# A change to a kernel

A Trainium2 kernel in raw Bass. Each change is traced through the code before it is run; then its result is given, and at the end why.

## The kernel

This version passes the check below. Parts that the changes do not touch are left out, as marked.

~~~python
import math
from collections import namedtuple
from contextlib import ExitStack
import concourse.bass as bass
from concourse import mybir
F32, BF16, U32, F32R = mybir.dt.float32, mybir.dt.bfloat16, mybir.dt.uint32, mybir.dt.float32r
ALU, ACT, AX = mybir.AluOpType, mybir.ActivationFunctionType, mybir.AxisListType
P = 128
B, S, E = 8, 1024, 256
H, D = 16, 16
VD = 2 * D
VC = VD
VO = VD + 1
EC = E // P
# ... lines 15 to 18 left out
SB = S // P
# ... lines 20 to 25 left out
CNT = -(-S // CW)
ZL = 2 * P
NE, NG, INTER, NSH = 16, 4, 128, 2
NX = NE + NSH
EPG = NE // NG
TT = 2 * P
# ... lines 32 to 35 left out
class Chain:
    def __init__(self, eng, sem, per_turn=0):
        self.eng, self.sem, self.per, self.base, self.n = eng, sem, per_turn, 0, 0
    def turn(self, g):
        assert self.n in (0, self.per), (self.n, self.per)
        self.base, self.n = g * self.per, 0
# ... lines 42 to 49 left out
def at(ap, g):
    one = ap[g:g + 1] if isinstance(g, int) else ap[bass.ds(g, 1)]
# ... lines 52 to 74 left out
class Mem:
    def __init__(self, nc, ctx, tag):
        self.nc, self.ctx, self.tag, self.own = nc, ctx, tag, []
    def sb(self, name, shape, dt=F32):
        return self.ctx.enter_context(self.nc.sbuf_tensor(f"{self.tag}_{name}", shape, dt))
    def ps(self, name, shape=(P, 512)):
        return self.ctx.enter_context(self.nc.psum_tensor(f"{self.tag}_{name}", list(shape), F32))
    def sem(self, name):
        self.own.append(self.nc.semaphore(f"{self.tag}_{name}").__enter__())
# ... lines 84 to 90 left out
    def sb(self, name, shape, dt=F32):
        t = self.nc.alloc_sbuf_tensor_at(f"{self.tag}_{name}", shape, dt, offset=self.offset)
        self.offset += -(-math.prod(shape[1:]) * 4 // 32) * 32
        return t
# ... lines 95 to 113 left out
    for one in own:
# ... lines 115 to 124 left out
def prepare(nc, ctx, I, C, total):
# ... lines 126 to 175 left out
    def round_qk(act):
        act.wait_ge(C["s_qkv"], 32)
        nc.scalar.activation(C["wqk"][:].bitcast(F32R), qkf[:], ACT.Copy).then_inc(rounded, 1)
    def round_v(act):
        act.wait_ge(centre, 3)
        nc.scalar.activation(C["wv"][:].bitcast(F32R), vf[:], ACT.Copy).then_inc(rounded, 1)
# ... lines 182 to 185 left out
    def fill_z(act, ready):
        act.wait_ge(vec, FILTERS)
        act.wait_ge(z_clear, 1)
        for k in range(K):
            act.activation(C["z"][:, :, P - 1 - k], C["filt"][:, :, k], ACT.Copy).then_inc(ready, 1)
# ... lines 191 to 239 left out
def expert_weights(I, C):
    w = []
    for n, (we, ws) in enumerate((("We1", "ws1"), ("We3", "ws3"))):
        for c in range(EC):
            col = (n * EC + c) * INTER
            w.append((C["xw"][:, :, col:col + INTER], I[we].rearrange("e (c p) n -> c p e n", p=P)[c], C["s_moe"]))
            w.append((C["sw"][:, :, col:col + INTER], I[ws].rearrange("(c p) (x n) -> c p x n", p=P, x=NSH)[c], C["s_moe"]))
    col = 2 * EC * INTER
    w += [(C["xw"][:, :, col:col + E], I["We2"].rearrange("e p n -> p e n"), C["s_moe"]),
          (C["sw"][:, :, col:col + E], I["ws2"].rearrange("(x p) n -> p x n", p=P), C["s_moe"]),
          (C["xw"][:, :, col + E:col + 2 * E], I["be2"].partition_broadcast(P), C["s_moe"]),
# ... lines 251 to 260 left out
def project(nc, ctx, I, C, pre, tp, x_in, parts, values):
# ... lines 262 to 273 left out
    TQ = 4
    TW = EC * FF // TQ
# ... lines 276 to 285 left out
    xg = x_in.rearrange("(g t p) e -> g p t e", p=P, t=GT)
# ... lines 287 to 297 left out
    def sync(sp, between):
        for g, more in enumerate(pre.sync):
            sp.dma_start(x[:, g], xg[g]).then_inc(x_loaded[g], 16)
            more(sp)
        for g in range(G):
            if g + 2 < G:
                sp.wait_ge(xn_ready, g + 1)
                sp.dma_start(x[:, g % 2], xg[g + 2]).then_inc(x_loaded[g % 2], 16)
# ... lines 306 to 316 left out
    def gpsimd(pool):
# ... lines 318 to 323 left out
        def ternary(n, q):
            w, exact = (C[k][:].rearrange("p c n -> p (c n)")[:, q * TW:(q + 1) * TW] for k in (("w1t", "w1r"), ("w2t", "w2r"))[n])
            done = Chain(pool, tern_steps)
            done.n = 5 * (n * TQ + q)
# ... lines 328 to 332 left out
        for g in range(G):
# ... lines 334 to 338 left out
            if TERN_AT <= g < TERN_AT + 2 * TQ:
                ternary((g - TERN_AT) // TQ, (g - TERN_AT) % TQ)
        pool.wait_ge(rstd_ready, G)
    def vector(v):
        st = Chain(v, stat, 2 * GT)
        def statistics(g):
            st.turn(g)
# ... lines 346 to 391 left out
    def scalar(act):
        round_qk, round_v, exponentials, fill_z = pre.scalar
        round_qk(act)
        def xt_copy(g):
            if g >= 2:
                act.wait_ge(v_ready, (g - 1) * GT)
            for c in range(EC):
                act.wait_ge(tp_ready, g * EC + c + 1)
                act.activation(xh[:, g % 2, c].bitcast(F32R), tp[c][:], ACT.Copy).then_inc(xh_ready, 1)
        def high_of(k):
# ... lines 402 to 404 left out
            act.activation(pt[:, k % NQ, 0], qk[k % 4][:], ACT.Copy).then_inc(hi_ready, 1)
        def mid_of(k):
            act.wait_ge(qk_split, k + 1)
            act.activation(pt[:, k % NQ, 1], rest[:, k % 4], ACT.Copy).then_inc(mid_ready, 1)
        def values_of(g, t):
# ... lines 410 to 412 left out
            act.activation(vs[:, g % 2, :, t, 0:VC - 1], vp[t % 2][:].rearrange("p (h v) -> p h v", h=H)[:, :, 0:VC - 1],
                           ACT.Copy).then_inc(v_copied, 1)
# ... lines 415 to 480 left out
def attend(nc, keep, first, I, C, parts, values, heads):
# ... lines 482 to 504 left out
    for before, step in ((2, ("rows", 0)), (3, ("turn", 1)), (27, ("turn", 0))):
        RING.insert(before, step)
# ... lines 507 to 511 left out
    def ring_step(t, k):
        kind, n = RING[k]
        pair = {"max": t + 2, "rows": t + 1, "turn": t - n}[kind]
# ... lines 515 to 523 left out
    with ExitStack() as ctx:
# ... lines 525 to 589 left out
        def tensor(pe):
# ... lines 591 to 594 left out
            def up_to(keys, row, w):
                return bass.AP(keys.tensor, keys.offset, (keys.ap[0], (w // 2 - P + VC + row, 2), (1, w // 2)))
# ... lines 597 to 620 left out
            def turn_sums(t, x):
                k = RING_NO["turn", t, x]
# ... lines 623 to 672 left out
        def scalar(act):
            def copy_o(t, x):
                act.wait_ge(pv_done, t * NGR + SUMS[x])
                if t:
                    act.wait_ge(ring_read, RING_NO["turn", t - 1, x] + 1)
                act.activation(ot[:, x], op[:], ACT.Copy).then_inc(o_copied, 1)
# ... lines 679 to 691 left out
        def gpsimd(pool, between):
            done = Chain(pool, summed)
            steps, mc = Chain(pool, scaled), Chain(pool, mp_steps, 3)
            def max_parts(t):
                mc.turn(t)
# ... lines 697 to 703 left out
            def add_up(t, x):
                k = 2 * t + x
                pool.wait_ge(ring_read, RING_NO["turn", t, x] + 1)
# ... lines 707 to 752 left out
        def vector(v):
# ... lines 754 to 780 left out
            def norm(t, x):
                k, no = 2 * t + x, RING_NO["turn", t, x]
                nch.turn(k)
# ... lines 784 to 786 left out
                if k:
                    v.wait_ge(ring_read, RING_NO["turn", t - 1 + x, 1 - x] + 1)
# ... lines 789 to 811 left out
class Power:
    def __init__(self, C, before, asked, told):
        self.asked, self.told, self.C, self.before = asked, told, C, before
    def request(self, ins):
        ins.then_inc(self.asked, 1)
    def receive(self, v, k):
        v.wait_ge(self.told, self.before + k + 1)
# ... lines 819 to 821 left out
    def serve(self, nc, pool, var, rstd, k):
        pool.wait_ge(self.asked, self.before + k + 1)
# ... lines 824 to 829 left out
def turn_order():
# ... lines 831 to 834 left out
    before = {one: n for n, one in enumerate(order)}
# ... lines 836 to 838 left out
    return order, before, last
def merge_and_ffn(nc, ctx, early, I, C, heads, x_in, x_out, batch_stored):
# ... lines 841 to 851 left out
    tp, hp, ya, yo = ([m.ps(f"{n}{i}") for i in range(2)] for n in ("tp", "hp", "ya", "yo"))
    h_loaded, x_loaded, x_stored = m.sems("h_loaded", 2), m.sems("x_loaded", 2), m.sems("x_stored", 2)
    (own_steps, tp_ready, tp_copied, ya_ready, ya_scale, ya_read, x1_ready, x1_scale, xn_ready,
     xl_ready, hid_ready, gelu_done, lo_ready, yo_ready, yo_read, y_scale, yf_ready, out_ready) = (m.sem(n) for n in (
        "own_steps", "tp_ready", "tp_copied", "ya_ready", "ya_scale", "ya_read", "x1_ready", "x1_scale",
        "xn_ready", "xl_ready", "hid_ready", "gelu_done", "lo_ready", "yo_ready", "yo_read", "y_scale", "yf_ready", "out_ready"))
    power = Power(C, 0, C["var_ready"], C["rstd_ready"])
    chunks, before, last = turn_order()
    def turned(g, c):
        return before[g, c] + 1
    w1r, w2r = C["w1r"], C["w2r"]
    xg = x_in.rearrange("(g t p) e -> g p t e", p=P, t=GT)
# ... lines 864 to 867 left out
    def load_x(sp, g):
        sp.dma_start(xs[:, g % 2], at(xg, g)).then_inc(x_loaded[g % 2], 16)
# ... lines 870 to 905 left out
    def tensor(pe, conv_part):
# ... lines 907 to 946 left out
        def down(g, t):
            if g and t % 2 == 0:
                pe.wait_ge(yo_read, 2 * (g - 1) + t // 2 + 1)
            for n in range(FM):
                if t == 0:
                    pe.wait_ge(lo_ready, g * FM + n + 1)
                for part in (ht, hl):
                    ins = nc.tensor.matmul(yo[t // 2][:, t % 2 * E:(t % 2 + 1) * E], part[:, n, t * P:(t + 1) * P].bitcast(F32R),
                                           w2r[:, n].bitcast(F32R), start=(n == 0 and part is ht), stop=(n == FM - 1 and part is hl))
            ins.then_inc(yo_ready, 1)
# ... lines 957 to 977 left out
    def scalar(act, conv_part):
        def merge_in(g, c):
            act.wait_ge(tp_ready, turned(g, c))
            act.activation(mt[:, c], tp[c % 2][:], ACT.Copy).then_inc(tp_copied, 1)
        def x_group(g):
            for c in range(EC):
                act.wait_ge(tp_ready, turned(g, HC + c))
                act.activation(xt[:, g % 2, c].bitcast(F32R), tp[c % 2][:], ACT.Copy).then_inc(tp_copied, 1)
        def scaled(dst, src, n, t):
            return act.activation(dst, src, ACT.Identity, bias=nmr[:, n, t:t + 1], scale=rstd[:, n, t:t + 1])
# ... lines 988 to 1007 left out
        def gelu(g, n):
# ... lines 1009 to 1011 left out
            act.activation(hf[:, n], hp[n % 2][:], ACT.Gelu, bias=C["b1"][:, n:n + 1])
            act.activation(ht[:, n].bitcast(F32R), hp[n % 2][:], ACT.Gelu, bias=C["b1"][:, n:n + 1]).then_inc(gelu_done, 1)
# ... lines 1014 to 1038 left out
    def vector(v, conv_part):
# ... lines 1040 to 1064 left out
        def finish_stats(g):
            if g:
                v.wait_ge(yf_ready, g)
            for n in range(2):
                v.wait_ge(yo_ready, g * GT + 2 * n + 2)
                v.tensor_tensor(yb[:, 2 * n:2 * n + 2], yo[n][:].rearrange("p (t e) -> p t e", t=2),
# ... lines 1071 to 1110 left out
    return Stage(m, sync, gpsimd, tensor, scalar, vector, (load_first, load_next, (tp, ya, hp, yo), merged, rows_stored))
# ... lines 1112 to 1188 left out
def conv_turns():
    order = []
    for b in range(-2, B):
        for n in range(CNT):
            if b >= 0 and 3 <= n < 6:
                order.append(("c", b, 0, n - 3))
            if b + 2 < B and n in (6, 7):
                order.append(("x", b + 2, 0, n - 6))
            if b >= 0 and n >= 7:
                order.append(("c", b, 1, n - 7))
        if b >= 0:
            order.append(("c", b, 1, 2))
# ... lines 1201 to 1205 left out
def convolve(nc, ctx, I, C, x_in, x_out, low, merge_ends, banks, merged, rows_stored):
    XC = CNT * CW + 2 * PAD
    XB = 4
# ... lines 1209 to 1220 left out
    bias, bias_h, bias_t = (xs[0:2, 2, 2 * n:2 * n + 2].rearrange("p t e -> p (t e)") for n in range(3))
    band, cw2, cb2 = m.sb("band", [P, H, CW]), m.sb("cw2", [P, EC, E]), m.sb("cb2", [P, E])
    sg, glu, cs = m.sb("sg", [P, 2, E]), m.sb("glu", [P, 2, CNT, E]), m.sb("cs", [P, EC, CNT, P])
    yb, ct = late.sb("yb", [P, SB, E]), late.sb("ct", [P, EC, CNT * CW])
    assert m.offset <= C["xw_at"] and late.offset <= merge_ends
    tp, gp, cv, yo = banks
    x_loaded, x_stored = m.sems("x_loaded", XB), m.sems("x_stored", XB)
    w1_loaded, band_loaded, w2_loaded = m.sem("w1_loaded"), m.sem("band_loaded"), m.sem("w2_loaded")
    (pads, w1_round, w1_rest, bias_steps, in_steps, out_steps, in_scale, out_scale, xn_ready, x_turned, xh_ready, xl_ready,
     gate_ready, sig_done, glu_done, cv_ready, cv_copied, c_turned, ct_ready, yo_ready, yo_read, yn_ready, out_ready) = (m.sem(n) for n in (
         "pads", "w1_round", "w1_rest", "bias_steps", "in_steps", "out_steps", "in_scale", "out_scale", "xn_ready", "x_turned", "xh_ready",
         "xl_ready", "gate_ready", "sig_done", "glu_done", "cv_ready", "cv_copied", "c_turned", "ct_ready", "yo_ready",
# ... lines 1233 to 1238 left out
    xg = x_in.rearrange("(b t p) e -> b p t e", p=P, t=SB)
    og = x_out.rearrange("(b t p) e -> b p t e", p=P, t=SB)
    def sync(sp):
        def load(b):
            for g in range(2 * b, 2 * b + 2):
                rows_stored(sp, g)
            sp.dma_start(xs[:, b % XB], xg[b]).then_inc(x_loaded[b % XB], 16)
        def first():
# ... lines 1247 to 1249 left out
            for r in range(2):
                sp.dma_start(bias[r:r + 1].rearrange("o (n p) -> o n p", p=P), I["cb1"].rearrange("p n -> n p").unsqueeze(0),
# ... lines 1252 to 1276 left out
    def tensor(pe):
# ... lines 1278 to 1321 left out
        def mixed(b, t):
# ... lines 1323 to 1325 left out
            for c in range(EC):
                ins = nc.tensor.matmul(yo[t // 2 % 2][:, t % 2 * E:(t % 2 + 1) * E], ct[:, c, t * P:(t + 1) * P],
                                       cw2[:, c], start=(c == 0), stop=(c == EC - 1))
            ins.then_inc(yo_ready, 1)
# ... lines 1330 to 1366 left out
    def scalar(act):
        def scaled(dst, src, n, t):
            return act.activation(dst, src, ACT.Identity, bias=nmr[:, n, t:t + 1], scale=rstd[:, n, t:t + 1])
# ... lines 1370 to 1377 left out
        def round_x(b, h, c):
# ... lines 1379 to 1382 left out
            act.activation(xh[:, c, PAD + h * GN:PAD + (h + 1) * GN].bitcast(F32R), tp[k % 2][:], ACT.Copy).then_inc(xh_ready, 1)
        def sigmoid(b, n):
# ... lines 1385 to 1388 left out
            act.activation(sg[:, k % 2], gp[k % 2][:, E:2 * E], ACT.Sigmoid).then_inc(sig_done, 1)
        def copy_filtered(b, g):
# ... lines 1391 to 1395 left out
            act.activation(cs[0:CW, c, :, first * D:end * D].rearrange("p i (s d) -> p s i d", d=D),
                           cv[k % 2][0:CW, 0:(end - first) * CNT * D].rearrange("p (s i d) -> p s i d", s=end - first, i=CNT),
                           ACT.Copy).then_inc(cv_copied, 1)
        def copy_turned(b, c, q):
            k = place["c", b, c, q]
            act.wait_ge(c_turned, nth[order[k]] + 1)
            if b and c == 0 and q == 0:
                act.wait_ge(yo_ready, b * SB)
            act.activation(ct[:, c, q * TP * CW:(q + 1) * TP * CW], tp[k % 2][:, 0:TP * CW], ACT.Copy).then_inc(ct_ready, 1)
# ... lines 1405 to 1409 left out
        def ffn_part(g, n):
            if g == G - 2 and n == FM - 1:
                act.wait_ge(w1_loaded, 48)
                act.activation(cw1h[:].bitcast(F32R), cw1[:], ACT.Copy).then_inc(w1_round, 1)
                act.activation(bias_h.bitcast(F32R), bias, ACT.Copy).then_inc(w1_round, 1)
# ... lines 1415 to 1447 left out
    def vector(v):
# ... lines 1449 to 1474 left out
        def gated(b, n):
            k = b * CNT + n
            v.wait_ge(sig_done, k + 1)
            if b >= 2 and n == 0:
                v.wait_ge(cv_ready, (b - 1) * NGR)
            v.tensor_tensor(glu[:, b % 2, n], gp[k % 2][:, 0:E], sg[:, k % 2], ALU.mult).then_inc(glu_done, 1)
        def add_bias(b, n):
            v.wait_ge(yo_ready, b * SB + 2 * n + 2)
            if b and n == 0:
                v.wait_ge(out_ready, 2 * b)
            v.tensor_tensor(yb[:, 2 * n:2 * n + 2], yo[n % 2][:].rearrange("p (t e) -> p t e", t=2),
# ... lines 1486 to 1491 left out
        def ffn_part(g, n):
# ... lines 1493 to 1501 left out
            if g == G - 2 and n == FM - 1:
# ... lines 1503 to 1507 left out
                v.scalar_tensor_tensor(out=bias_t, in0=bias_h, scalar=-2.0, in1=bias, op0=ALU.mult, op1=ALU.add)\
# ... lines 1509 to 1519 left out
        def rest(ffn_stats, ffn_scales, ffn_finish):
            for b in range(-1, B + 1):
                for n in range(CNT):
                    if 0 <= b + 1 < B:
                        if b == -1 and n == 0:
                            ffn_stats()
                        gated(b + 1, n)
# ... lines 1527 to 1541 left out
                        scales(1, asked["out", b - 1], out_scale)
                    if b + 2 < B and n == 4:
                        scales(0, asked["in", b + 2], in_scale)
                    if b >= 1 and n in (6, 7):
                        finish(b - 1, n - 6)
                    if b + 2 < B and n in (6, 7):
                        rest_x(b + 2, 0, n - 6)
                if 0 <= b < B:
                    add_bias(b, 0)
                    add_bias(b, 1)
                if b + 2 < B:
                    for c in range(EC):
                        rest_x(b + 2, 1, c)
                if 0 <= b < B:
                    add_bias(b, 2)
                    add_bias(b, 3)
        return ffn_part, rest
    return Stage(m, sync, gpsimd, tensor, scalar, vector, None)
def experts(nc, I, C, x_in, x_out):
    NT2 = (2 * B * S + NE * (TT - 1)) // TT
    REG = B * S + TT
    DUMP = NE * REG
    LEAST = 2 * B * S // TT
    NDUMP = NT2 - LEAST
    SPARE = DUMP - LEAST * TT
    TQ = TT // P
    XB = 4
# ... lines 1569 to 1574 stand in the diff
    outs = nc.dram_tensor("moe_outs", (2 * B * S + XB * TT, E), F32, kind="Internal").ap()
    with ExitStack() as ctx:
        m = Mem(nc, ctx, "moe")
        sh = m.sb("sh", [P, G, GT, E])
        work = m.sb("work", [P, 2 * GT * E + XN * 2 * GT * RW + 2 * EC * GN + 4 * GN])
        class Cut:
            def __init__(self, mem, start=0):
                self.mem, self.col = mem, start
            def take(self, dims, **sizes):
                n = math.prod(sizes.values())
                self.col += n
                assert self.col <= self.mem.shape[1]
                return self.mem[:, self.col - n:self.col].rearrange(f"p ({dims}) -> p {dims}", **sizes)
        first = Cut(work)
# ... lines 1589 to 1598 stand in the diff
        stats, mv, var, rstd = m.sb("stats", [P, GT, 6]), m.sb("mv", [P, GT, 2]), m.sb("var", [P, GT]), m.sb("rstd", [P, 2, GT])
        nmr = m.sb("nmr", [P, 2, GT])
        lg, ex, sc = m.sb("lg", [P, GT, NE]), m.sb("ex", [P, 2, GT, NE]), m.sb("sc", [P, GT, NE])
        mx, sm = m.sb("mx", [P, GT]), m.sb("sm", [P, GT])
        pairs, gs = m.sb("pairs", [P, GT * NG, 6]), m.sb("gs", [P, GT, NG])
        g1, g2, gr = m.sb("g1", [P, GT, NG, NG]), m.sb("g2", [P, GT, NG, NG]), m.sb("gr", [P, GT, NG])
        pen = m.sb("pen", [P, GT, NG])
        best, eq = m.sb("best", [P, GT]), m.sb("eq", [P, GT, NE])
        pick, prod = m.sb("pick", [P, 2, 2, GT, NE]), m.sb("prod", [P, 2, GT, NE])
        sel = m.sb("sel", [P, GT, NE], BF16)
        pos, base = m.sb("pos", [P, GT, NE]), m.sb("base", [P, NE])
        gate_w = m.sb("gate_w", [P, XB, TQ])
        slot_f, slot = m.sb("slot_f", [P, 2 * GT]), m.sb("slot", [P, G, 2 * GT], U32)
        rev, number, first_row = m.sb("rev", [P, NE]), m.sb("number", [P, NE]), m.sb("first_row", [P, NE])
        upper, ones_b, lower = m.sb("upper", [P, P], BF16), m.sb("ones_b", [P, P], BF16), m.sb("lower", [P, NE, NE])
        steps, tile_no = m.sb("steps", [P, B * S // TT]), m.sb("tile_no", [P, 1])
        n_of, over = m.sb("n_of", [P, NE]), hh[:, 0].rearrange("p (e n) -> p e n", e=NE)
        tri, ends, starts = m.sb("tri", [P, NE, NE]), m.sb("ends", [P, NE]), m.sb("starts", [P, NE])
# ... lines 1617 to 1627 stand in the diff
        (consts, own_steps, scale_ready, xn_ready, tp_ready, xt_ready, lg_ready, lg_shift, exp_done, weighed, sel_ready, cum_ready, slots_ready,
         h1_ready, h3_ready, silu_done, h_done, y_ready, sh_ready, zeros_stored, tab_ready, tabt_ready, rows_ready, w13_ready,
         xgt_ready, tx_ready, hx_ready, sx_done, gx_done, yx_ready, yo_ready, ids_set, ids_ready, yn_ready, out_ready) = (m.sem(n) for n in (
            "consts", "own_steps", "scale_ready", "xn_ready", "tp_ready", "xt_ready", "lg_ready", "lg_shift", "exp_done", "weighed", "sel_ready",
            "cum_ready", "slots_ready", "h1_ready", "h3_ready", "silu_done", "h_done", "y_ready", "sh_ready", "zeros_stored",
            "tab_ready", "tabt_ready", "rows_ready", "w13_ready", "xgt_ready", "tx_ready", "hx_ready", "sx_done", "gx_done",
            "yx_ready", "yo_ready", "ids_set", "ids_ready", "yn_ready", "out_ready"))
        power = Power(C, 3 * G, C["var_ready"], C["rstd_ready"])
        xw, sw = C["xw"], C["sw"]
        NC = 14
        xg_in = x_in.rearrange("(g t p) e -> g p t e", p=P, t=GT)
        yin = outs[0:2 * B * S].rearrange("(g t p k) e -> g p t k e", p=P, t=GT, k=2)
        og = x_out.rearrange("(g t p) e -> g p t e", p=P, t=GT)
        block = ctx.enter_context(nc.Block())
        @block.sync
        def _(sp):
            def tile_rows(first):
                return rows[bass.ds(first, TT)].rearrange("(p t) e -> p (t e)", t=TQ)
            def load_tile(i):
                if i >= XB:
                    sp.wait_ge(tx_ready, i - XB + 1)
                    sp.wait_ge(ids_ready, i - XB + 1)
                    sp.wait_ge(weights_kept, i - XB + 1)
                first = sp.value_load(tab_i[0:1, 0, i:i + 1], min_val=0, max_val=DUMP + (NDUMP - 1) * TT)
                sp.dma_start(xg[:, i % XB].rearrange("p t e -> p (t e)"), tile_rows(first)).then_inc(xg_loaded[i % XB], 16)
            for g in range(2):
                sp.dma_start(xs[:, g], at(xg_in, g)).then_inc(x_loaded[g], 16)
            sp.wait_ge(consts, NC)
            for n in range(NDUMP):
                sp.dma_start(rows[DUMP + n * TT:DUMP + (n + 1) * TT].rearrange("(p t) e -> p (t e)", t=TQ), zero[:].rearrange("p t e -> p (t e)")).then_inc(zeros_stored, 16)
# ... lines 1658 to 1661 left out
            for e in range(0, NE, 2):
                first = sp.value_load(pad_i[0:1, e:e + 1], min_val=0, max_val=DUMP)
                sp.dma_start(tile_rows(first), zero[:].rearrange("p t e -> p (t e)")).then_inc(zeros_stored, 16)
# ... lines 1665 to 1669 left out
            for i in range(NT2):
# ... lines 1671 to 1673 left out
            for r in range(XB):
                sp.wait_ge(yo_stored[r], 16 * TQ * ((NT2 + XB - 1 - r) // XB))
            for g in range(YB):
                sp.dma_start(yg[:, g], at(yin, g)).then_inc(y_loaded[g], 16)
            for g in range(G):
                if g + YB < G:
                    sp.wait_ge(C["var_ready"], power.before + G + g + 1)
# ... lines 1681 to 1688 left out
        def _(pool):
            pool.memset(zero[:, :, 0:E], 0.0).then_inc(consts, 1)
            pool.memset(zero[:, :, GW:RW], 0.0).then_inc(consts, 1)
            pool.iota(zero[:, :, E:GW], [[1, TQ], [TT, XB]], base=2 * B * S, channel_multiplier=TQ, allow_small_or_imprecise_dtypes=True).then_inc(consts, 1)
# ... lines 1693 to 1697 left out
            pool.iota(steps[:], [[TT, B * S // TT]], base=0, channel_multiplier=0, allow_small_or_imprecise_dtypes=True).then_inc(consts, 1)
            pool.iota(tile_no[:], [[0, 1]], base=0, channel_multiplier=1, allow_small_or_imprecise_dtypes=True).then_inc(consts, 1)
            pool.iota(number[:], [[1, NE]], base=0, channel_multiplier=0, allow_small_or_imprecise_dtypes=True).then_inc(consts, 1)
            pool.iota(dump_row[:], [[TT, NT2]], base=SPARE, channel_multiplier=0, allow_small_or_imprecise_dtypes=True).then_inc(consts, 1)
            pool.wait_ge(consts, 12)
            pool.affine_select(out=upper[:], in_=upper[:], compare_op=ALU.is_gt, fill=0.0, base=0,
                               pattern=[[1, P]], channel_multiplier=-1).then_inc(consts, 1)
            pool.affine_select(out=lower[:], in_=lower[:], compare_op=ALU.is_ge, fill=0.0, base=0,
                               pattern=[[1, NE], [-1, NE]], channel_multiplier=0).then_inc(consts, 1)
            def send(g):
                if g >= XN:
                    pool.wait_ge(scattered[g % XN], 16 * 2 * GT * (g // XN))
                pool.iota(xn[:, g % XN, :, :, E:GW], [[1, 2], [2 * P, GT], [0, XB]], base=2 * g * GN, channel_multiplier=2,
                          allow_small_or_imprecise_dtypes=True).then_inc(ids_set, 1)
                pool.wait_ge(ids_set, g + 1)
                pool.wait_ge(xn_ready, 2 * g + 2)
                pool.wait_ge(slots_ready, g + 1)
                for t in range(GT):
                    for k in range(2):
                        n = k * GT + t
                        pool.indirect_dma_start(out=rows[:, :], out_offset=bass.IndirectOffsetOnAxis(ap=slot[:, g, n:n + 1], axis=0),
                                                in_=xn[:, g % XN, k, t], in_offset=None).then_inc(scattered[g % XN], 16)
            for g in range(2):
                power.serve(nc, pool, var[:], rstd[:, g], g)
            for g in range(G):
                if g + 2 < G:
                    power.serve(nc, pool, var[:], rstd[:, g % 2], g + 2)
                if g:
                    send(g - 1)
# ... lines 1727 to 1746 stand in the diff
        @block.tensor
        def _(pe):
            def transposes(g):
                pe.wait_ge(xn_ready, 2 * g + 1)
                pe.wait_ge(xt_ready, g * EC)
                if g >= 2:
                    pe.wait_ge(sh_ready, 2 * (g - 1))
                for c in range(EC):
                    for t in range(GT):
                        ins = nc.tensor.transpose(tp[c][:, t * P:(t + 1) * P], xn[:, g % XN, 0, t, c * P:(c + 1) * P], C["ident"][:])
                    ins.then_inc(tp_ready, 1)
            def logits(g):
                pe.wait_ge(xt_ready, (g + 1) * EC)
                if g:
                    pe.wait_ge(lg_shift, g)
                for t in range(GT):
                    for c in range(EC):
                        ins = nc.tensor.matmul(rt[:, t * NE:(t + 1) * NE], xt[:, g % 2, c, t * P:(t + 1) * P], C["gw"][:, c],
                                               start=(c == 0), stop=(c == EC - 1))
                ins.then_inc(lg_ready, 1)
            def hidden(g, x):
                if g:
                    pe.wait_ge(h_done, 2 * (g - 1) + x + 1)
                for n, (dst, ready) in enumerate(((h1, h1_ready), (h3, h3_ready))):
                    for c in range(EC):
                        ins = nc.tensor.matmul(dst[x][:], sw[:, x, n * W3 + c * P:n * W3 + (c + 1) * P], xt[:, g % 2, c],
# ... lines 1773 to 1783 left out
            def down(g):
# ... lines 1785 to 1787 left out
                for t in range(GT):
                    for x in range(2):
                        ins = nc.tensor.matmul(y[t // 2][:, t % 2 * E:(t % 2 + 1) * E], hh[:, x, t * P:(t + 1) * P], sw[:, x, W2:W2 + E],
# ... lines 1791 to 1796 left out
            logits(0)
            for g in range(G):
                hidden(g, 0)
                if g + 1 < G:
                    transposes(g + 1)
                hidden(g, 1)
                if g + 1 < G:
                    logits(g + 1)
                down(g)
                counts(g)
            pe.wait_ge(tab_ready, 2)
            for n in range(2):
                ins = nc.tensor.matmul(tp[0][0:1, n * P:n * P + NT2], tab[0:NT2, n:n + 1], C["ident"][0:NT2, 0:NT2], start=True, stop=True)
            ins.then_inc(tabt_ready, 1)
            pe.wait_ge(rows_ready, 5)
            pe.wait_ge(sh_ready, 2 * G)
            def turn(i):
                pe.wait_ge(xg_loaded[i % XB], 16 * (i // XB + 1))
                if i >= 2:
                    pe.wait_ge(xgt_ready, i - 1)
                for c in range(EC):
                    for t in range(TQ):
                        ins = nc.tensor.transpose(tx[i % 2][:, c * TT + t * P:c * TT + (t + 1) * P], xg[:, i % XB, t, c * P:(c + 1) * P], C["ident"][:])
                ins.then_inc(tx_ready, 1)
            def expert(i):
                return bass.ds(pe.value_load(tab_i[0:1, 1, i:i + 1], min_val=0, max_val=NE - 1), 1)
# ... lines 1823 to 1854 stand in the diff
                for c in range(EC):
                    act.wait_ge(tp_ready, g * EC + c + 1)
                    if g >= 2:
                        act.wait_ge(h3_ready, 2 * (g - 1))
                    act.activation(xt[:, g % 2, c], tp[c][:], ACT.Copy).then_inc(xt_ready, 1)
            def exps(g):
                act.wait_ge(lg_shift, g + 1)
                if g >= 2:
                    act.wait_ge(weighed, g - 1)
                act.activation(ex[:, g % 2], lg[:], ACT.Exp).then_inc(exp_done, 1)
            def normal(g):
                act.wait_ge(scale_ready, g + 1)
                if g >= XN:
                    act.wait_ge(scattered[g % XN], 16 * 2 * GT * (g // XN))
                for k in range(2):
                    for t in range(GT):
                        ins = act.activation(xn[:, g % XN, k, t, 0:E], xs[:, g % 2, t], ACT.Identity, bias=nmr[:, g % 2, t:t + 1],
                                             scale=rstd[:, g % 2, t:t + 1])
                    ins.then_inc(xn_ready, 1)
            act.wait_ge(x_loaded[0], 16)
            normal(0)
            inputs(0)
            exps(0)
            act.wait_ge(x_loaded[1], 16)
            normal(1)
            for g in range(G):
                for x in range(2):
                    act.wait_ge(h1_ready, 2 * g + x + 1)
                    if g:
                        act.wait_ge(h_done, 2 * (g - 1) + x + 1)
                    act.activation(si[:, x], h1[x][:], ACT.Silu, bias=C["xb1"][:, NE + x:NE + x + 1]).then_inc(silu_done, 1)
                    if x == 0 and g + 1 < G:
                        inputs(g + 1)
                if g + 1 < G:
                    exps(g + 1)
                if g + 2 < G:
# ... lines 1891 to 1905 stand in the diff
                act.dma_start(rows[bass.ds(first, TT)].rearrange("(p t) e -> p (t e)", t=TQ), zero[:].rearrange("p t e -> p (t e)")).then_inc(zeros_stored, 16)
# ... lines 1907 to 1923 stand in the diff
                    act.wait_ge(out_ready, g)
                for t in range(GT):
                    ins = act.activation(yn[:, t], ya[:, g % 2, t], ACT.Identity, bias=nmr[:, g % 2, t:t + 1], scale=rstd[:, g % 2, t:t + 1])
                ins.then_inc(yn_ready, 1)
        @block.vector
        def _(v):
            own = Chain(v, own_steps)
            T3 = [P, GT, NE]
            def pre_stats(g):
                v.wait_ge(x_loaded[g % 2], 16 * (g // 2 + 1))
                if g >= 2:
                    v.wait_ge(xn_ready, 2 * (g - 2) + 2)
                mean_var(v, own, C["go"], lambda t: xs[:, g % 2, t], stats, mv, GT)
                power.request(v.tensor_scalar(var[:], mv[:, :, 1], EPS, None, ALU.add))
            def scales(k, r):
                power.receive(v, k)
                v.scalar_tensor_tensor(out=nmr[:, r], in0=mv[:, :, 0], scalar=-1.0, in1=rstd[:, r], op0=ALU.mult, op1=ALU.mult).then_inc(scale_ready, 1)
            def shift(g):
                v.wait_ge(lg_ready, g + 1)
                got = rt[:, 0:GT * NE].rearrange("p (t e) -> p t e", t=GT)
                own.link(v.tensor_reduce(mx[:], got, AX.X, ALU.max))
                v.tensor_tensor(lg[:], got, bcast(mx[:].unsqueeze(2), T3), ALU.subtract).then_inc(lg_shift, 1)
            s4 = sc[:].rearrange("p t (g e) -> p (t g) e", g=NG)
            s5 = sc[:].rearrange("p t (g e) -> p t g e", g=NG)
            G4 = [P, GT, NG, NG]
            theirs, ours = bcast(gs[:].unsqueeze(2), G4), bcast(gs[:].unsqueeze(3), G4)
# ... lines 1950 to 2006 left out
            v.tensor_copy(xw[:, :, BI], C["xb1"][:, 0:NE]).then_inc(rows_ready, 1)
            v.tensor_copy(xw[:, :, BI + 1], C["xb3"][:, 0:NE]).then_inc(rows_ready, 1)
# ... lines 2009 to 2025 left out
                    shift(g + 1)
                two_experts(g)
                keep(g)
            slots(G - 1)
            v.tensor_copy(pad_i[:], base[0:1]).then_inc(rows_ready, 1)
            own.link(v.tensor_tensor(n_of[:], base[:], first_row[:], ALU.subtract))
            n_steps = B * S // TT
            own.link(v.tensor_tensor(over[:], bcast(n_of[:].unsqueeze(2), [P, NE, n_steps]), bcast(steps[:].unsqueeze(1), [P, NE, n_steps]), ALU.is_gt))
            own.link(v.tensor_reduce(n_of[:], over[:], AX.X, ALU.add))
            own.link(v.tensor_tensor(tri[:], lower[:], bcast(n_of[:].unsqueeze(1), [P, NE, NE]), ALU.mult))
            own.link(v.tensor_reduce(ends[:], tri[:], AX.X, ALU.add))
            own.link(v.tensor_tensor(starts[:], ends[:], n_of[:], ALU.subtract))
            own.mark(v.tensor_scalar(hit[:], ends[:], tile_no[:], None, ALU.is_gt))
            own.link(v.tensor_scalar(part[:], starts[:], tile_no[:], None, ALU.is_gt))
            own.link(v.tensor_tensor(hit[:], hit[:], part[:], ALU.subtract))
            own.link(v.scalar_tensor_tensor(out=starts[:], in0=starts[:], scalar=-float(TT), in1=first_row[:], op0=ALU.mult, op1=ALU.add))
            own.mark(v.scalar_tensor_tensor(out=starts[:], in0=starts[:], scalar=-float(SPARE), in1=hit[:], op0=ALU.add, op1=ALU.mult))
            own.link(v.tensor_tensor(part[:], number[:], hit[:], ALU.mult))
            v.tensor_reduce(tab[:, 0:1], starts[:], AX.X, ALU.add).then_inc(tab_ready, 1)
            v.tensor_reduce(tab[:, 1:2], part[:], AX.X, ALU.add).then_inc(tab_ready, 1)
            v.wait_ge(tabt_ready, 1)
            v.tensor_tensor(tab_i[:, 0], tp[0][0:1, 0:NT2], dump_row[:], ALU.add).then_inc(rows_ready, 1)
            v.tensor_copy(tab_i[:, 1], tp[0][0:1, P:P + NT2]).then_inc(rows_ready, 1)
            def expert(i):
                return bass.ds(v.value_load(tab_i[0:1, 1, i:i + 1], min_val=0, max_val=NE - 1), 1)
            def part_of(one, a, b):
                return xw[:, one, a:b].rearrange("p x n -> p (x n)")
# ... lines 2053 to 2061 stand in the diff
                if i >= XB:
                    v.wait_ge(yo_ready, i - XB + 1)
                v.tensor_copy(gate_w[:, i % XB], xg[:, i % XB, :, GW]).then_inc(weights_kept, 1)
            def biased(i, one):
# ... lines 2066 to 2072 stand in the diff
                v.tensor_tensor(yo[:, i % XB], yo[:, i % XB], bcast(gate_w[:, i % XB].unsqueeze(2), [P, TQ, E]), ALU.mult).then_inc(yo_ready, 1)
# ... lines 2074 to 2088 stand in the diff
                for k in range(2):
                    own.link(v.tensor_tensor(ya[:, r], yg[:, g % YB, :, k], ya[:, r] if k else sh[:, g], ALU.add))
            def out_var(g):
                mean_var(v, own, C["go"], lambda t: ya[:, g % 2, t], stats, mv, GT)
                power.request(v.tensor_scalar(var[:], mv[:, :, 1], EPS, None, ALU.add))
            def finish(g):
                v.wait_ge(yn_ready, g + 1)
                v.wait_ge(x_back[g % XR], 16 * (g // XR + 1))
                if g >= 2:
                    v.wait_ge(x_stored[g % 2], 16 * (g // 2))
                v.tensor_tensor(xo[:, g % 2], xr[:, g % XR], yn[:], ALU.add).then_inc(out_ready, 1)
            combine(0)
            out_var(0)
            for g in range(G):
                if g + 1 < G:
                    combine(g + 1)
                scales(G + g, g % 2)
                if g + 1 < G:
                    out_var(g + 1)
                finish(g)
def program(nc, I, out):
    with ExitStack() as ctx:
        m = Mem(nc, ctx, "c")
        C = {
            "neglam": m.sb("neglam", [P, B * H]),
            "ident": m.sb("ident", [P, P]), "fold": m.sb("fold", [P, 2 * VO]),
            "thr": m.sb("thr", [P, 2, 2]), "identb": m.sb("identb", [P, P], BF16), "mask": m.sb("mask", [P, P], BF16),
# ... lines 2116 to 2118 left out
            "sw": m.sb("sw", [P, NSH, 2 * EC * INTER + E]),
# ... lines 2120 to 2132 left out
        C["xw"] = nc.alloc_sbuf_tensor_at("c_xw", XW, F32, offset=C["xw_at"])
        project_attend_ffn_conv(nc, I, C, parts, values, heads, I["x"], x2, x3)
        experts(nc, I, C, x3, out)
def layouts(a):
# ... lines 2137 to 2145 left out
    return {
# ... lines 2147 to 2157 left out
        "xb1": np.concatenate([c(a["L1_ffn_be1"].T), by(a["L1_ffn_bs1"], NSH)], axis=1),
        "xb3": np.concatenate([c(a["L1_ffn_be3"].T), by(a["L1_ffn_bs3"], NSH)], axis=1),
# ... lines 2160 to 2174 left out
~~~

## The check

Each version is built for the chip and then run in the instruction-level simulator with its race detector on. The run must end, and the outputs must be finite and agree with the reference within bounds. A version can fail by a data race, a semaphore race, a deadlock, NaN or inf, wrong values, a read of memory that it has not written, or a refusal by the build. The simulator fills memory that was never written with NaN and refuses most reads of bytes that still belong to an earlier tile.

## Change 1, to the kernel above

~~~diff
--- before.py
+++ after.py
@@ -1569,6 +1569,7 @@
     GW = E + XB
     RW = GW + 1
     XN, YB, XR = 4, 5, 7
+    DEEP, IB = 3, 8
     EVERY = NT2 // (XR + 1)
     W3, W2, BE2, BI = 2 * INTER, 4 * INTER, 4 * INTER + E, 4 * INTER + 2 * E
     rows = nc.dram_tensor("moe_rows", (DUMP + NDUMP * TT, RW), F32, kind="Internal").ap()
@@ -1589,10 +1590,13 @@
         xs, xn = first.take("r t e", r=2, t=GT, e=E), first.take("r k t e", r=XN, k=2, t=GT, e=RW)
         xt, si, hh = first.take("r c n", r=2, c=EC, n=GN), first.take("x n", x=2, n=GN), first.take("x n", x=2, n=GN)
         second = Cut(work)
-        xg, xgt = second.take("r t e", r=XB, t=TQ, e=RW), second.take("r c n", r=2, c=EC, n=TT)
-        yo, sg, hg = second.take("r t e", r=XB, t=TQ, e=E), second.take("r n", r=2, n=TT), second.take("r n", r=2, n=TT)
-        wx = second.take("r n", r=2, n=W2)
+        xg, yo = second.take("r t e", r=XB, t=TQ, e=RW), second.take("r t e", r=XB, t=TQ, e=E)
         xr = second.take("r t e", r=XR, t=GT, e=E)
+        over_sw = Cut(C["sw"][:].rearrange("p x n -> p (x n)"))
+        homes = (second, second, over_sw)
+        xgt, sg, hg, wx = ([home.take(dims, **sizes) for home in homes] for dims, sizes in (
+            ("c n", dict(c=EC, n=TT)), ("a n", dict(a=1, n=TT)), ("a n", dict(a=1, n=TT)), ("a n", dict(a=1, n=W2))))
+        sg, hg, wx = ([one[:, 0] for one in three] for three in (sg, hg, wx))
         third = Cut(C["xw"][:].rearrange("p e n -> p (e n)"))
         yg, ya = third.take("r t k e", r=YB, t=GT, k=2, e=E), third.take("r t e", r=2, t=GT, e=E)
         yn, xo = third.take("t e", t=GT, e=E), third.take("r t e", r=2, t=GT, e=E)
@@ -1617,11 +1621,11 @@
         hit, part, tab = m.sb("hit", [P, NE]), m.sb("part", [P, NE]), m.sb("tab", [P, 2])
         dump_row = m.sb("dump_row", [1, NT2])
         tab_i, pad_i = m.sb("tab_i", [1, 2, NT2], U32), m.sb("pad_i", [1, NE], U32)
-        zero, ident_u = m.sb("zero", [P, TQ, RW]), m.sb("ident_u", [P, XB, TQ], U32)
+        zero, ident_u = m.sb("zero", [P, TQ, RW]), m.sb("ident_u", [P, IB, TQ], U32)
         bank = [m.ps(f"b{i}") for i in range(8)]
         tp, rt, ct, h1, h3 = bank[0:2], bank[2], bank[3], bank[4:6], bank[6:8]
         y = tp
-        tx, hx, yx = bank[0:2], bank[2:4], bank[4:6]
+        tx, hx, yx = bank[0:2], bank[2:5], bank[5:8]
         x_loaded, scattered, x_stored = m.sems("x_loaded", 2), m.sems("scattered", XN), m.sems("x_stored", 2)
         xg_loaded, yo_stored, y_loaded, x_back = m.sems("xg_loaded", XB), m.sems("yo_stored", XB), m.sems("y_loaded", YB), m.sems("x_back", XR)
         weights_kept, unweighted = m.sem("weights_kept"), m.sem("unweighted")
@@ -1727,20 +1731,20 @@
             send(G - 1)
             def ids(i):
                 pool.wait_ge(xg_loaded[i % XB], 16 * (i // XB + 1))
-                if i >= XB:
-                    pool.wait_ge(yo_stored[i % XB], 16 * TQ * (i // XB))
-                pool.tensor_copy(ident_u[:, i % XB], xg[:, i % XB, :, E + i % XB]).then_inc(ids_ready, 1)
+                if i >= IB:
+                    pool.wait_ge(yo_stored[i % XB], 16 * TQ * ((i - IB) // XB + 1))
+                pool.tensor_copy(ident_u[:, i % IB], xg[:, i % XB, :, E + i % XB]).then_inc(ids_ready, 1)
             def send_back(i):
                 pool.wait_ge(ids_ready, i + 1)
                 pool.wait_ge(yo_ready, i + 1)
                 for t in range(TQ):
-                    pool.indirect_dma_start(out=outs[:, :], out_offset=bass.IndirectOffsetOnAxis(ap=ident_u[:, i % XB, t:t + 1], axis=0),
+                    pool.indirect_dma_start(out=outs[:, :], out_offset=bass.IndirectOffsetOnAxis(ap=ident_u[:, i % IB, t:t + 1], axis=0),
                                             in_=yo[:, i % XB, t], in_offset=None).then_inc(yo_stored[i % XB], 16)
-            for i in range(2):
+            for i in range(3):
                 ids(i)
             for i in range(NT2):
-                if i + 2 < NT2:
-                    ids(i + 2)
+                if i + 3 < NT2:
+                    ids(i + 3)
                 send_back(i)
             for g in range(G):
                 power.serve(nc, pool, var[:], rstd[:, g % 2], G + g)
@@ -1823,32 +1827,33 @@
             def inner(i):
                 pe.wait_ge(xgt_ready, i + 1)
                 pe.wait_ge(w13_ready, i + 1)
-                if i >= 2:
-                    pe.wait_ge(gx_done, i - 1)
+                if i >= DEEP:
+                    pe.wait_ge(gx_done, i - DEEP + 1)
                 for n in range(2):
                     for c in range(EC):
-                        ins = nc.tensor.matmul(hx[i % 2][:, n * TT:(n + 1) * TT], wx[:, i % 2, n * W3 + c * P:n * W3 + (c + 1) * P], xgt[:, i % 2, c],
+                        ins = nc.tensor.matmul(hx[i % DEEP][:, n * TT:(n + 1) * TT], wx[i % DEEP][:, n * W3 + c * P:n * W3 + (c + 1) * P], xgt[i % DEEP][:, c],
                                                start=(c == 0), stop=(c == EC - 1))
                 ins.then_inc(hx_ready, 1)
             def outer(i, one):
                 pe.wait_ge(gx_done, i + 1)
-                if i >= 2:
-                    pe.wait_ge(yo_ready, i - 1)
+                if i >= DEEP:
+                    pe.wait_ge(unweighted, i - DEEP + 1)
                 for t in range(TQ):
-                    ins = nc.tensor.matmul(yx[i % 2][:, t * E:(t + 1) * E], hg[:, i % 2, t * P:(t + 1) * P], xw[:, one, W2:W2 + E].rearrange("p x n -> p (x n)"),
+                    ins = nc.tensor.matmul(yx[i % DEEP][:, t * E:(t + 1) * E], hg[i % DEEP][:, t * P:(t + 1) * P], xw[:, one, W2:W2 + E].rearrange("p x n -> p (x n)"),
                                            start=True, stop=True)
                 ins.then_inc(yx_ready, 1)
             turn(0)
-            before = None
+            turn(1)
+            behind = []
             for i in range(NT2):
-                if i + 1 < NT2:
-                    turn(i + 1)
-                one = expert(i)
+                if i + 2 < NT2:
+                    turn(i + 2)
+                behind.append(expert(i))
                 inner(i)
-                if i:
-                    outer(i - 1, before)
-                before = one
-            outer(NT2 - 1, before)
+                if i >= 2:
+                    outer(i - 2, behind.pop(0))
+            for i in range(NT2 - 2, NT2):
+                outer(i, behind.pop(0))
         @block.scalar
         def _(act):
             def inputs(g):
@@ -1891,15 +1896,15 @@
                     normal(g + 2)
             def copy_in(i):
                 act.wait_ge(tx_ready, i + 1)
-                if i >= 2:
-                    act.wait_ge(hx_ready, i - 1)
-                act.activation(xgt[:, i % 2].rearrange("p c n -> p (c n)"), tx[i % 2][:], ACT.Copy).then_inc(xgt_ready, 1)
+                if i >= DEEP:
+                    act.wait_ge(hx_ready, i - DEEP + 1)
+                act.activation(xgt[i % DEEP].rearrange("p c n -> p (c n)"), tx[i % 2][:], ACT.Copy).then_inc(xgt_ready, 1)
             def weights(i):
-                if i >= 2:
-                    act.wait_ge(hx_ready, i - 1)
+                if i >= DEEP:
+                    act.wait_ge(hx_ready, i - DEEP + 1)
                 e = act.value_load(tab_i[0:1, 1, i:i + 1], min_val=0, max_val=NE - 1)
                 one = xw[:, bass.ds(e, 1), 0:W2].rearrange("p a n -> p (a n)")
-                act.activation(wx[:, i % 2, 0:W2], one, ACT.Copy).then_inc(w13_ready, 1)
+                act.activation(wx[i % DEEP], one, ACT.Copy).then_inc(w13_ready, 1)
             act.wait_ge(rows_ready, 3)
             for e in range(1, NE, 2):
                 first = act.value_load(pad_i[0:1, e:e + 1], min_val=0, max_val=DUMP)
@@ -1907,17 +1912,18 @@
             act.wait_ge(rows_ready, 5)
             for r in range(XN):
                 act.wait_ge(scattered[r], 16 * 2 * GT * G // XN)
-            weights(0)
-            copy_in(0)
+            for i in range(2):
+                weights(i)
+                copy_in(i)
             for i in range(NT2):
-                if i + 1 < NT2:
-                    weights(i + 1)
-                    copy_in(i + 1)
+                if i + 2 < NT2:
+                    weights(i + 2)
+                    copy_in(i + 2)
                 e = act.value_load(tab_i[0:1, 1, i:i + 1], min_val=0, max_val=NE - 1)
                 act.wait_ge(hx_ready, i + 1)
-                if i >= 2:
-                    act.wait_ge(gx_done, i - 1)
-                act.activation(sg[:, i % 2], hx[i % 2][:, 0:TT], ACT.Silu, bias=xw[:, bass.ds(e, 1), BI:BI + 1].rearrange("p x n -> p (x n)")).then_inc(sx_done, 1)
+                if i >= DEEP:
+                    act.wait_ge(gx_done, i - DEEP + 1)
+                act.activation(sg[i % DEEP], hx[i % DEEP][:, 0:TT], ACT.Silu, bias=xw[:, bass.ds(e, 1), BI:BI + 1].rearrange("p x n -> p (x n)")).then_inc(sx_done, 1)
             for g in range(G):
                 act.wait_ge(scale_ready, G + g + 1)
                 if g:
@@ -2053,9 +2059,9 @@
             def gated(i, one):
                 v.wait_ge(hx_ready, i + 1)
                 v.wait_ge(sx_done, i + 1)
-                if i >= 2:
-                    v.wait_ge(yx_ready, i - 1)
-                v.scalar_tensor_tensor(out=hg[:, i % 2], in0=hx[i % 2][:, TT:2 * TT], scalar=part_of(one, BI + 1, BI + 2), in1=sg[:, i % 2],
+                if i >= DEEP:
+                    v.wait_ge(yx_ready, i - DEEP + 1)
+                v.scalar_tensor_tensor(out=hg[i % DEEP], in0=hx[i % DEEP][:, TT:2 * TT], scalar=part_of(one, BI + 1, BI + 2), in1=sg[i % DEEP],
                                        op0=ALU.add, op1=ALU.mult).then_inc(gx_done, 1)
             def keep_weights(i):
                 v.wait_ge(xg_loaded[i % XB], 16 * (i // XB + 1))
@@ -2066,7 +2072,7 @@
                 v.wait_ge(yx_ready, i + 1)
                 if i >= XB:
                     v.wait_ge(yo_stored[i % XB], 16 * TQ * (i // XB))
-                v.tensor_tensor(yo[:, i % XB], yx[i % 2][:].rearrange("p (t e) -> p t e", t=TQ),
+                v.tensor_tensor(yo[:, i % XB], yx[i % DEEP][:].rearrange("p (t e) -> p t e", t=TQ),
                                 bcast(part_of(one, BE2, BE2 + E).unsqueeze(1), [P, TQ, E]), ALU.add).then_inc(unweighted, 1)
                 v.wait_ge(unweighted, i + 1)
                 v.wait_ge(weights_kept, i + 1)
@@ -2074,15 +2080,18 @@
             v.wait_ge(rows_ready, 5)
             for r in range(XN):
                 v.wait_ge(scattered[r], 16 * 2 * GT * G // XN)
-            before = None
+            behind = []
+            for i in range(2):
+                keep_weights(i)
             for i in range(NT2):
-                one = expert(i)
-                gated(i, one)
-                keep_weights(i)
-                if i:
-                    biased(i - 1, before)
-                before = one
-            biased(NT2 - 1, before)
+                behind.append(expert(i))
+                gated(i, behind[-1])
+                if i + 2 < NT2:
+                    keep_weights(i + 2)
+                if i >= 2:
+                    biased(i - 2, behind.pop(0))
+            for i in range(NT2 - 2, NT2):
+                biased(i, behind.pop(0))
             def combine(g):
                 r = g % 2
                 v.wait_ge(y_loaded[g % YB], 16 * (g // YB + 1))
~~~

### Trace

1. The hunks, in order.
   - Constants: `DEEP, IB = 3, 8`.
   - Views of `work`: `xg`, `yo`, `xr`, then two copies each of `xgt`, `sg`, `hg`, `wx`. The third copies lie over `C["sw"]`.
   - `ident_u` grows to 8 slots. Banks become `hx` 2:5 and `yx` 5:8.
   - Pool: `ids` runs 3 ahead with slot `i % IB`.
   - PE: `inner` and `outer` use `DEEP`, `turn` runs 2 ahead, `outer` lags by 2 and waits `unweighted`.
   - Scalar: `weights`/`copy_in` run 2 ahead, with slots mod 3.
   - Vector: `gated` slots mod 3, `biased` reads `yx[i % DEEP]`, `keep_weights` runs 2 ahead, `biased` lags by 2.

2. Constants. `NT2` = (16384 + 16·255)//256 = 20464//256 = 79. TT = 256, TQ = 2, E = 256, RW = 261, W2 = 512. GT is not printed; the shapes fit GT = 4, GN = 512, G = 16.

3. Space in `work`. The width is 2048 + 4·2·4·261 (8352) + 2048 + 2048 = 14496 columns. The second cut takes xg 2088, yo 2048 and xr 7168, which is 11304. It then takes 1024 + 512 + 512 + 1024 = 3072, for 14376 in all, so the assert holds. `sw` has 2·(512 + 256) = 1536 columns, and the third copies take 512 + 256 + 256 + 512 = 1536, an exact fit. `ident_u` grows by 32 bytes per partition, which is negligible.

4. Do the moved views collide with the first phase? `xgt` now lies at 11304..12328 (over xt), `sg` and `hg` at 12328..13352 (over xt, si), and `wx` at 13352..14376 (over si, hh). The scalar engine writes them only after `act.wait_ge(rows_ready, 5)`. The fourth and fifth increments follow `v.wait_ge(tabt_ready, 1)`, and that PE matmul comes after `down(G-1)`. The Trainium skill's TensorE page says matmuls start and end in program order, so the reads of hh, xt and sw are over. Vector's reads of si and `over` precede its own `rows_ready` updates in the in-order queue. `yo` now covers xn slot 0, and vector waits all `scattered` counts before writing it. `xr` at 4136..11304 covers xn and xt. Sync's waits before those loads are left out and are not guessed at.

5. Banks. hx[2] is bank 4 (formerly h1[0]) and yx is 5, 6, 7 (h1[1], h3). Their first-phase readers finish before `rows_ready` reaches 5, on which PE waits. `inner(3)` writes bank 2 after `gx_done` >= 1, meaning gated(0) has read it. gated(0) itself waited `sx_done` >= 1, so the scalar read is also finished. No collision appears there.

6. `outer(3)` waits `unweighted` >= 1: biased(0) has finished reading yx[0]. `hg`: gated(3) waits `yx_ready` >= 1. `sg`: silu(3) waits `gx_done` >= 1. `xgt` and `wx`: tile 3 waits `hx_ready` >= 1. All of these match a depth of three.

7. `turn(i+2)` before `inner(i)`: `turn(2)` waits `xgt_ready` >= 1, given by `copy_in(0)` in the scalar prologue, which needs only `tx_ready` 1 from `turn(0)`. At i=1, `turn(3)` needs `xgt_ready` 2, from `copy_in(1)`, also in the prologue. At i=2, `turn(4)` needs xg slot 0 reloaded. `load_tile(4)` waits `tx_ready` >= 1, `ids_ready` >= 1 and `weights_kept` >= 1, and all three arrive.

8. Pool. `ids(0..2)`, then at i=0 `ids(3)`, then `send_back(0)` with `yo_ready` >= 1. `ids(8)`, in trip 5, waits `yo_stored[0]` >= 32·1, the completion of tile 0's sends, which were issued in trip 0. Slot 8 % 8 = 0 was last used by tile 0, so the count fits.

9. Vector, by hand. Does `keep_weights` still find its `yo_ready` count when it runs two ahead? Its body holds `if i >= XB: v.wait_ge(yo_ready, i - XB + 1)` with XB = 4. Only the end of the biased step increments `yo_ready`: `... ALU.mult).then_inc(yo_ready, 1)`, once per tile, on this same vector queue.
   - Prologue: keep_weights(0) and (1), no `yo_ready` wait.
   - i=0: gated(0), keep_weights(2). `if i >= 2` is false.
   - i=1: gated(1), keep_weights(3). Still no biased step; `yo_ready` = 0.
   - i=2: gated(2), then `if i + 2 < NT2: keep_weights(i + 2)`, which is keep_weights(4). Since 4 >= 4, it waits `yo_ready` >= 1. The call `biased(i - 2, ...)`, biased(0), stands after it.

10. Can anything else raise `yo_ready`? Pool and vector wait on it, and the old PE wait is gone. No other printed line increments it. Vector is therefore held at a wait that only its own later instruction could satisfy.

11. The old order for comparison: trip 4 ran keep_weights(4) after trips 1 to 3 had run biased(0) to biased(2), so `yo_ready` was 3. In the new order the general trip i needs i-1 while only i-2 biased steps have been issued. The shortage is one on every trip from 2 onward.

12. How the others stop. Pool stays in `send_back(0)` on `yo_ready` >= 1, after `ids(3)`. Sync can load tile 4 but not tile 5, since `ids_ready` stays at 4 while vector stays at `weights_kept` 4. PE runs until `inner(6)` at the latest, since `gx_done` stays at 3, and starves earlier on its loads. Nobody frees vector.

13. Weighing. The views, banks and depth-three waits show no fault in printed lines, and nothing looks illegal for the build. The self-wait in step 9 depends on no data and no timing, so it is met on every schedule at vector's third tile trip. The forecast is a run that never ends: vector waits for `yo_ready` >= 1 in keep_weights(4) ahead of biased(0).

Verdict before the run: it deadlocks (chance of passing: 2 in 100).

### Result

The version deadlocked.

~~~text
DeadlockException: Deadlock detected!
simulate(): machine quiescent with 6 timeline(s) still parked — deadlock:
  Core 0: DVE waits for an instruction of its own.
  Core 0: DVE is stuck at I-89115 (TensorCopy, kernel.py:2070): moe_yo_ready (Sem144) is 0 and must be >= 1. DVE I-89126 (TensorTensor, kernel.py:2079) would add 1, but comes 4 instructions after this wait, on the same engine; 78 more instructions would add to it.
  Core 0: PE is stuck at I-81210 (EventSemaphore, just before kernel.py:1842): moe_gx_done (Sem142) is 3 and must be >= 4. DVE I-89139 (TensorScalarPtr, kernel.py:2064) would add 1, but comes 10 instructions after I-89115, where DVE is stuck; 75 more instructions would add to it.
  Core 0: SP is stuck at I-77435 (EventSemaphore, just before kernel.py:1655): moe_ids_ready (Sem146) is 4 and must be >= 5. PL I-79247 (TensorCopy, kernel.py:1736) would add 1, but comes 4 instructions after I-79241, where PL is stuck; 74 more instructions would add to it.
  Core 0: PL is stuck at I-79241 (RegisterMove, just before kernel.py:1741): moe_yo_ready (Sem144) is 0 and must be >= 1. DVE I-89126 (TensorTensor, kernel.py:2079) would add 1, but comes 4 instructions after I-89115, where DVE is stuck; 78 more instructions would add to it.
  Core 0: ACT is stuck at I-84514 (EventSemaphore, just before kernel.py:1901): moe_tx_ready (Sem139) is 8 and must be >= 9. PE I-81226 (Matmult, kernel.py:1823) would add 1, but comes 8 instructions after I-81210, where PE is stuck; 70 more instructions would add to it.
~~~

## Trying a fix

Step 9 found it: DVE's `moe_yo_ready` wait, 0 where 1 is needed, is keep_weights(4), placed ahead of biased(0), the TensorTensor 4 instructions later. The new trip order did this. Swapping the two calls issues biased(i - 2) first and keeps the `gate_w` guard and both lags.

~~~diff
--- before.py
+++ after.py
@@ -2087,8 +2087,8 @@
                 behind.append(expert(i))
                 gated(i, behind[-1])
+                if i >= 2:
+                    biased(i - 2, behind.pop(0))
                 if i + 2 < NT2:
                     keep_weights(i + 2)
-                if i >= 2:
-                    biased(i - 2, behind.pop(0))
             for i in range(NT2 - 2, NT2):
                 biased(i, behind.pop(0))
~~~

In trip i, keep_weights(i + 2) needs `yo_ready` >= i - 1, exactly what biased(i - 2) now supplies just before it. biased(i - 2) needs outer(i - 2); the load of tile i + 2 ahead of it needs only keep_weights(i - 2), from trip i - 4, so no new cycle shows. The remaining risk is a fault hidden so far: the moved `xr` views under left-out sync waits, or three held expert registers. Passing is likely. Chance of passing: 86 in 100.

The patched version passed the check.

The run confirms that issuing `biased(i - 2)` first ends the self-wait; it was simulated only, not run on a chip. This cures the fault. Only the order of the two calls changes: `keep_weights` still runs two tiles ahead, and both lags and the depth of three stay. The forecast's "needs only keep_weights(i - 2)" is false: from tile 4 on, `load_tile` also waits on `tx_ready` and `ids_ready`. Tiles 4 and 5 get their `weights_kept` counts from the prologue.

## Why change 1 failed

A wait on a semaphore that only its own in-order queue raises can be met only if enough increments stand before it on that queue. The Trainium skill's TensorE page calls the DVE's queue strict FIFO, so the version that deadlocked would hang on a chip as well (not run).

Before the change, `biased` ran one tile behind and `keep_weights` took the current tile, which left room. In trip i of the new loop, the wait still protects the slot of `gate_w` that tile i-2 used.

The trace in hindsight. The forecast was right; step 9 decided it, and steps 10 and 11 count correctly.
- Step 4, "The scalar engine writes them": `hg` is written by the vector engine, in `gated`, also after `rows_ready` >= 5.
- Step 12, "not tile 5": `load_tile(5)` needs `ids_ready` and `weights_kept` >= 2, both at 4. SP stops at `load_tile(8)`, which needs 5.
- Step 12, "starves earlier on its loads": `tx_ready` is 8, so `turn(7)` ran. The PE stops in trip 5 at `outer(3)`, on `gx_done` >= 4.

Step 4 left SP's hidden waits before the `xr` loads open, and step 2 took GT = 4 from shapes. The deadlock came before most tiles ran and settled little about the banks and views. The patched version ran to its end with them, and the check found no fault there.

To carry over. When a step with a wait moves ahead in its loop, or the step that raises its semaphore moves back, and both are on one in-order engine, count per trip how many increments that engine has already issued before the wait, beginning with the first trip in which the wait is active. Where another engine raises the semaphore, ask instead whether its increment depends on anything behind the wait.
